# Finer-grained output stores for the last batch, with their completion semaphores and final wait counts

A Trainium2 kernel in raw Bass, reviewed for correctness before it was run.

## The reference

~~~python
import numpy as np
import jax
import jax.numpy as jnp
def _softmax(x, axis=-1):
    return jax.nn.softmax(x, axis=axis)
def _gelu(x):
    return jax.nn.gelu(x, approximate=True)
def _silu(x):
    return jax.nn.silu(x)
def _sigmoid(x):
    return jax.nn.sigmoid(x)
def _layernorm(x, axis=-1, eps=1e-05):
    m = jnp.mean(x, axis=axis, keepdims=True)
    v = jnp.var(x, axis=axis, keepdims=True)
    return (x - m) / jnp.sqrt(v + eps)
def _scatter_add(tgt, idx, src, axis=0):
    return tgt.at[idx].add(src)
def _segment_sum(src, seg, n):
    return jax.ops.segment_sum(src, seg, n)
kernel_name = 'mk_adaln_ffn_d1_seqx_r2_a01515'
def setup_inputs(seed: int=0):
    np.random.seed(seed)
    _w = jnp.asarray
    def _rec_inputs():
        import jax
        import jax.numpy as jnp
        _rk = jax.random.key(seed)
        x = -0.0002071 + 1 * jax.random.normal(jax.random.fold_in(_rk, 1), (16, 512, 512), jnp.float32)
        _lenS = 512 - jax.random.randint(jax.random.fold_in(_rk, 7), (16,), 0, max(1, 512 // 4) + 1, jnp.int32)
        _lenS2 = 512 - jax.random.randint(jax.random.fold_in(_rk, 8), (16,), 0, max(1, 512 // 4) + 1, jnp.int32)
        cond_8 = jax.random.uniform(jax.random.fold_in(_rk, 11), (16, 8), jnp.float32, 0.0, 0.983423)
        return (x, cond_8)
    x, cond_8 = _rec_inputs()
    def _L0_cond_setup():
        import jax, jax.numpy as jnp
        import numpy as np
        R = 16
        ALPHA = 32.0
        SCALING = ALPHA / R
        key = jax.random.key(seed)
        ks = jax.random.split(key, 6)
        B, T, C, O, E = (16, 750, 512, 512, 8)
        x = jax.random.normal(ks[0], (B, T, C), dtype=jnp.float32)
        w = jax.random.uniform(ks[1], (B, E), dtype=jnp.float32)
        W_base = jax.random.normal(ks[2], (O, C), dtype=jnp.float32) * 0.02
        b_base = jax.random.normal(ks[3], (O,), dtype=jnp.float32) * 0.02
        As = jax.random.normal(ks[4], (E, R, C), dtype=jnp.float32) * 0.02
        Bs = jax.random.normal(ks[5], (E, O, R), dtype=jnp.float32) * 0.02
        return {'x': x, 'w': w, 'W_base': W_base, 'b_base': b_base, 'As': As, 'Bs': Bs}
    _L0_cond_all = _L0_cond_setup()
    _L0_cond_in = {k: v for k, v in _L0_cond_all.items() if k in ('W_base', 'b_base', 'As', 'Bs')}
    del _L0_cond_all
    def _L0_ffn_setup():
        import jax, jax.numpy as jnp
        import numpy as np
        INT8_MAX = 127.0
        def _absmax_scale(x, axes):
            amax = jnp.max(jnp.abs(x), axis=axes, keepdims=True)
            return jnp.maximum(amax, 1e-12) / INT8_MAX
        key = jax.random.key(seed)
        k1, k2 = jax.random.split(key)
        lhs = jax.random.normal(k1, (4, 4096, 512), dtype=jnp.float32)
        rhs = jax.random.normal(k2, (512, 512), dtype=jnp.float32)
        return {'lhs': lhs, 'rhs': rhs}
    _L0_ffn_all = _L0_ffn_setup()
    _L0_ffn_in = {k: v for k, v in _L0_ffn_all.items() if k in ('rhs',)}
    del _L0_ffn_all
    return {'x': x, 'cond_8': cond_8, 'L0_cond_W_base': _L0_cond_in['W_base'], 'L0_cond_b_base': _L0_cond_in['b_base'], 'L0_cond_As': _L0_cond_in['As'], 'L0_cond_Bs': _L0_cond_in['Bs'], 'L0_ffn_rhs': _L0_ffn_in['rhs']}
def reference(x, cond_8, L0_cond_W_base, L0_cond_b_base, L0_cond_As, L0_cond_Bs, L0_ffn_rhs):
    import jax
    import jax.numpy as jnp
    def _L0_cond_ref(x, w, W_base, b_base, As, Bs):
        import jax, jax.numpy as jnp
        import numpy as np
        R = 16
        ALPHA = 32.0
        SCALING = ALPHA / R
        out = jnp.einsum('btc,oc->bto', x, W_base) + b_base
        h = jnp.einsum('btc,erc->bter', x, As)
        lora = jnp.einsum('bter,eor,be->bto', h, Bs, w)
        return out + lora * SCALING
    def _L0_ffn_ref(lhs, rhs):
        import jax, jax.numpy as jnp
        import numpy as np
        INT8_MAX = 127.0
        def _absmax_scale(x, axes):
            amax = jnp.max(jnp.abs(x), axis=axes, keepdims=True)
            return jnp.maximum(amax, 1e-12) / INT8_MAX
        lhs_scale = _absmax_scale(lhs, (2,))
        rhs_scale = _absmax_scale(rhs, (0,))
        q_lhs = jnp.clip(jnp.round(lhs / lhs_scale), -INT8_MAX, INT8_MAX).astype(jnp.int8)
        q_rhs = jnp.clip(jnp.round(rhs / rhs_scale), -INT8_MAX, INT8_MAX).astype(jnp.int8)
        acc = jax.lax.dot_general(q_lhs, q_rhs, (((2,), (0,)), ((), ())), preferred_element_type=jnp.int32)
        return acc.astype(jnp.float32) * lhs_scale * rhs_scale
    x = x + _L0_ffn_ref(_L0_cond_ref(x, cond_8, L0_cond_W_base, L0_cond_b_base, L0_cond_As, L0_cond_Bs), L0_ffn_rhs)
    return x
_drawn_inputs = setup_inputs
def setup_inputs(seed=0):
    import zlib
    import numpy as np
    out = dict(_drawn_inputs(seed))
    spreads = {}
    factors = {}
    for name, (base, spread) in spreads.items():
        noise = np.random.default_rng([zlib.crc32(name.encode()), seed]).standard_normal(out[name].shape)
        drawn = base * np.exp(spread * noise) if base else spread * noise
        out[name] = jnp.asarray(drawn.astype(out[name].dtype))
    for name, factor in factors.items():
        out[name] = (out[name] * factor).astype(out[name].dtype)
    return out
~~~

## The kernel before

This version passed the check below.

~~~python
import concourse.bass as bass
from concourse import mybir
from contextlib import ExitStack
P = 128
def adaln_ffn_kernel(nc, x, x_t, cond, w_base_t, bias, lora_a, lora_b, ffn_w_t, out):
    fp32, f32r, bf16 = mybir.dt.float32, mybir.dt.float32r, mybir.dt.bfloat16
    i16 = mybir.dt.int16
    ALU, ACT, AX = mybir.AluOpType, mybir.ActivationFunctionType, mybir.AxisListType
    B, TOK, C = x.shape
    ER = lora_a.shape[0]
    O = w_base_t.shape[1]
    N = ffn_w_t.shape[0]
    KC, KO, NB, NT = C // P, O // P, N // P, TOK // P
    PAIRS = B // 2
    TILES = B * NT
    PT = 2 * NT
    LORA_SCALE = 32.0 / 16
    INT8_MAX = 127.0
    TINY = 1e-12
    Q_OFF = 16384.0
    MAGIC = 1.5 * 2.0 ** 23
    assert ER == P and NT == KC == KO == NB == 4 and B % 2 == 0 and B >= 6
    ctx = ExitStack()
    with ctx:
        def sb(name, shape, dt=fp32):
            return ctx.enter_context(nc.sbuf_tensor(name, shape, dt))
        def pb(name, shape, dt=fp32):
            return ctx.enter_context(nc.psum_tensor(name, shape, dt))
        def sem(name):
            return ctx.enter_context(nc.semaphore(name))
        a_raw = sb("a_raw", [P, C])
        b_raw = sb("b_raw", [P, O])
        b_hi = sb("b_hi", [P, O], f32r)
        b_lo = sb("b_lo", [P, O], f32r)
        w_base = sb("w_base", [P, KC, O])
        bias_all = sb("bias_all", [P, O])
        cond_er = sb("cond_er", [P, B])
        ones = sb("ones", [P, P])
        ident = sb("ident", [P, P])
        ident_bf = sb("ident_bf", [P, P], bf16)
        warm = sb("warm", [P, O], bf16)
        f_raw = sb("f_raw", [P, NB, O])
        f_max = sb("f_max", [P, NB])
        f_step = sb("f_step", [P, NB])
        f_inv = sb("f_inv", [P, NB])
        f_round = sb("f_round", [P, NB, O])
        f_diag = sb("f_diag", [P, NB, P])
        f_scale = sb("f_scale", [P, N])
        f_q = sb("f_q", [P, KO, N], bf16)
        a_gated = sb("a_gated", [P, 2, C])
        a_hi = sb("a_hi", [P, 2, C], f32r)
        a_lo = sb("a_lo", [P, 2, C], f32r)
        w_first = sb("w_first", [P, KC, O])
        w_hi = sb("w_hi", [P, 2, KC, O], f32r)
        w_lo = sb("w_lo", [P, 2, KC, O], f32r)
        xt = sb("xt", [P, 2, KC, TOK])
        xt_hi = sb("xt_hi", [P, 2, KC, TOK], f32r)
        xt_lo = sb("xt_lo", [P, 2, KC, TOK], f32r)
        x_res = sb("x_res", [P, 2, NT, C])
        out_sb = sb("out_sb", [P, 2, NT, N])
        y_max = sb("y_max", [P, NT])
        y_scale = sb("y_scale", [P, NT])
        y_inv = sb("y_inv", [P, NT])
        q = sb("q", [P, 2, O])
        q_t = sb("q_t", [P, 2, KO, P], bf16)
        z = sb("z", [P, 2, N])
        w_ps = [pb(f"w_ps{i}", [P, O]) for i in range(2)]
        y_ps = [pb(f"y_ps{i}", [P, O]) for i in range(2)]
        t_ps = [pb(f"t_ps{i}", [P, O]) for i in range(2)]
        z_ps = [pb(f"z_ps{i}", [P, N]) for i in range(2)]
        a_in, b_in, cond_in, bias_in = (sem(n) for n in ("a_in", "b_in", "cond_in", "bias_in"))
        w_in = [sem(f"w_in{k}") for k in range(KC)]
        f_in = [sem(f"f_in{n}") for n in range(NB)]
        xt_first_in = [sem(f"xt_first_in{t}") for t in range(NT)]
        xt_in = [sem(f"xt_in{i}") for i in range(2)]
        x_in = [sem(f"x_in{i}") for i in range(2)]
        stored = [sem(f"stored{i}") for i in range(4)]
        warm_set = sem("warm_set")
        ones_set, ident_set, ident_bf_set = sem("ones_set"), sem("ident_set"), sem("ident_bf_set")
        b_hi_set, b_lo_set = sem("b_hi_set"), sem("b_lo_set")
        f_max_set, f_step_set, f_inv_set, f_round_set = (
            sem(n) for n in ("f_max_set", "f_step_set", "f_inv_set", "f_round_set"))
        f_transposed, f_q_set = sem("f_transposed"), sem("f_q_set")
        f_diag_set, f_spread, f_scale_set = sem("f_diag_set"), sem("f_spread"), sem("f_scale_set")
        a_gated_set, a_hi_set, a_lo_set = sem("a_gated_set"), sem("a_hi_set"), sem("a_lo_set")
        folded, w_eff_set, w_hi_set, w_lo_set = sem("folded"), sem("w_eff_set"), sem("w_hi_set"), sem("w_lo_set")
        xt_hi_set, xt_lo_set = sem("xt_hi_set"), sem("xt_lo_set")
        y_mm, y_set, y_max_set, y_scale_set, y_inv_set = (
            sem(n) for n in ("y_mm", "y_set", "y_max_set", "y_scale_set", "y_inv_set"))
        q_set, q_transposed, q_t_set = sem("q_set"), sem("q_transposed"), sem("q_t_set")
        z_mm, z_set, out_set = sem("z_mm"), sem("z_set"), sem("out_set")
        last_out_set, last_stored = sem("last_out_set"), [sem(f"last_stored{t}") for t in range(3)]
        block = ctx.enter_context(nc.Block())
        def wait(eng, s, n):
            if not isinstance(n, int) or n > 0:
                eng.wait_ge(s, n)
        def pairs(eng, body):
            body(0, True, False)
            with eng.Fori(1, PAIRS - 1) as i:
                body(i, False, False)
            body(PAIRS - 1, False, True)
        def a_chunk(t, s, k):
            return t[:, s, k * P:(k + 1) * P]
        @block.sync
        def _(sp):
            def load_xt(b, s):
                sp.dma_start(xt[:, s], x_t[bass.ds(b, 1)].rearrange("b (p k) t -> (b p) k t", k=KC)
                             ).then_inc(xt_in[s], 16)
            def load_x(b, s):
                sp.dma_start(x_res[:, s], x[bass.ds(b, 1)].rearrange("b (p t) c -> (b p) t c", t=NT)
                             ).then_inc(x_in[s], 16)
            def store(b, s, half):
                h = NT // 2
                dst = out[bass.ds(b, 1)].rearrange("b (p t) n -> (b p) t n", t=NT)
                sp.dma_start(dst[:, half * h:(half + 1) * h], out_sb[:, s, half * h:(half + 1) * h]
                             ).then_inc(stored[2 * s + half], 16)
            sp.dma_start(cond_er[:], cond).then_inc(cond_in, 16)
            sp.dma_start(a_raw[:], lora_a).then_inc(a_in, 16)
            sp.dma_start(b_raw[:], lora_b).then_inc(b_in, 16)
            def load_first_tile(t):
                src = x_t[0].rearrange("(p k) t -> p k t", k=KC)[:, :, t * P:(t + 1) * P]
                sp.dma_start(xt[:, 0, :, t * P:(t + 1) * P], src).then_inc(xt_first_in[t], 16)
            w_rows = w_base_t.rearrange("(p k) o -> p k o", k=KC)
            for k in range(KC):
                sp.dma_start(w_base[:, k], w_rows[:, k]).then_inc(w_in[k], 16)
                if k == 0:
                    load_first_tile(0)
            load_first_tile(1)
            sp.dma_start(bias_all[:], bias.unsqueeze(0).to_broadcast([P, O])).then_inc(bias_in, 16)
            load_first_tile(2)
            f_rows = ffn_w_t.rearrange("(n p) k -> n p k", p=P)
            for n in range(NB):
                sp.dma_start(f_raw[:, n], f_rows[n]).then_inc(f_in[n], 16)
            load_first_tile(3)
            load_xt(1, 1)
            load_x(0, 0)
            def pair(i, first, last):
                for s in range(2):
                    b = 2 * i + s
                    if not last:
                        wait(sp, xt_hi_set, NT * b + NT)
                        wait(sp, xt_lo_set, NT * b + NT)
                        if first and s == 0:
                            sp.wait_ge(y_mm, 1)
                        load_xt(b + 2, s)
                    if not (first and s == 0):
                        wait(sp, out_set, NT * b - NT // 2)
                        store(b - 1, 1 - s, 0)
                        wait(sp, out_set, NT * b)
                        store(b - 1, 1 - s, 1)
                    if not (last and s == 1):
                        load_x(b + 1, 1 - s)
            pairs(sp, pair)
            wait(sp, out_set, TILES - NT // 2)
            store(B - 1, 1, 0)
            last_rows = out[B - 1].rearrange("(p t) n -> p t n", t=NT)
            sp.wait_ge(out_set, TILES - 1)
            sp.dma_start(last_rows[:, NT - 2], out_sb[:, 1, NT - 2]).then_inc(last_stored[0], 16)
            for h in range(2):
                cols = slice(h * N // 2, (h + 1) * N // 2)
                sp.wait_ge(last_out_set, h + 1)
                sp.dma_start(last_rows[:, NT - 1, cols], out_sb[:, 1, NT - 1, cols]).then_inc(last_stored[1 + h], 16)
            for n, s in enumerate(stored):
                sp.wait_ge(s, 16 * (PAIRS if n < 3 else PAIRS - 1))
            for s in last_stored:
                sp.wait_ge(s, 16)
        @block.tensor
        def _(pe):
            def first_fold(k):
                wait(pe, w_eff_set, k - 1)
                nc.tensor.matmul(w_ps[k % 2][:], a_chunk(a_gated, 0, k), b_raw[:],
                                 start=True, stop=True).then_inc(folded, 1)
            def fold(f, s, k):
                wait(pe, w_lo_set, f - 1)
                ps = w_ps[k % 2]
                nc.tensor.matmul(ps[:], a_chunk(a_hi, s, k), b_hi[:], start=True, stop=False)
                nc.tensor.matmul(ps[:], a_chunk(a_hi, s, k), b_lo[:], start=False, stop=False)
                nc.tensor.matmul(ps[:], a_chunk(a_lo, s, k), b_hi[:], start=False, stop=True).then_inc(folded, 1)
            def first_product_chunk(k):
                pe.wait_ge(w_eff_set, k + 1)
                mm = nc.tensor.matmul(y_ps[0][:], xt[:, 0, k, 0:P], w_first[:, k],
                                      start=(k == 0), stop=(k == KC - 1))
                if k == KC - 1:
                    mm.then_inc(y_mm, 1)
            def product(j, b, s, t, by_tile):
                wait(pe, q_set, j - 1)
                if by_tile:
                    wait(pe, xt_hi_set, t + 1)
                    wait(pe, xt_lo_set, t + 1)
                new_chunks = t == (1 if by_tile else 0)
                ps = y_ps[t % 2]
                for k in range(KC):
                    hi = xt_hi[:, s, k, t * P:(t + 1) * P]
                    lo = xt_lo[:, s, k, t * P:(t + 1) * P]
                    if new_chunks:
                        wait(pe, w_hi_set, NT * b + k + 1)
                        if not by_tile:
                            wait(pe, xt_hi_set, NT * b + k + 1)
                    nc.tensor.matmul(ps[:], hi, w_hi[:, s, k], start=(k == 0), stop=False)
                    if new_chunks:
                        wait(pe, w_lo_set, NT * b + k + 1)
                    nc.tensor.matmul(ps[:], hi, w_lo[:, s, k], start=False, stop=False)
                    if new_chunks and not by_tile:
                        wait(pe, xt_lo_set, NT * b + k + 1)
                    mm = nc.tensor.matmul(ps[:], lo, w_hi[:, s, k], start=False, stop=(k == KC - 1))
                mm.then_inc(y_mm, 1)
            def halves(words):
                return words.bitcast(bf16).rearrange("p (c two) -> p c two", two=2)[:, :, 0]
            def transposes(j, t):
                wait(pe, q_set, j + 1)
                wait(pe, q_t_set, j - 1)
                to = t_ps[t % 2][:].bitcast(bf16)
                for k in range(KO):
                    tr = nc.tensor.transpose(to[:, k * P:(k + 1) * P], halves(q[:, t % 2])[:, k * P:(k + 1) * P],
                                             ident_bf[:])
                tr.then_inc(q_transposed, 1)
            def int8_product(j, t):
                wait(pe, q_t_set, j + 1)
                wait(pe, z_set, j - 1)
                for k in range(KO):
                    mm = nc.tensor.matmul(z_ps[t % 2][:], q_t[:, t % 2, k], f_q[:, k],
                                          start=(k == 0), stop=(k == KO - 1))
                mm.then_inc(z_mm, 1)
            def ffn_weights():
                for n in range(NB):
                    pe.wait_ge(f_round_set, n + 1)
                    for k in range(KO):
                        to = z_ps[k // 2][:].bitcast(bf16)[:, (k % 2) * N + n * P:(k % 2) * N + (n + 1) * P]
                        tr = nc.tensor.transpose(to, halves(f_round[:, n])[:, k * P:(k + 1) * P], ident_bf[:])
                tr.then_inc(f_transposed, 1)
                pe.wait_ge(f_diag_set, 1)
                pe.wait_ge(q_t_set, 1)
                nc.tensor.matmul(t_ps[0][:], ones[:], f_diag[:].rearrange("p n c -> p (n c)"),
                                 start=True, stop=True).then_inc(f_spread, 1)
            pe.wait_ge(warm_set, 1)
            for _ in range(8):
                nc.tensor.matmul(z_ps[0][:], warm[:, 0:P], warm[:], start=True, stop=True)
            pe.wait_ge(a_gated_set, 1)
            pe.wait_ge(b_in, 16)
            for k in range(3):
                first_fold(k)
            pe.wait_ge(xt_first_in[0], 16)
            first_product_chunk(0)
            first_fold(3)
            for k in range(1, KC):
                first_product_chunk(k)
            def pair(i, first, last):
                for s in range(2):
                    b = 2 * i + s
                    folds = not (last and s == 1)
                    for t in range(NT):
                        j = NT * b + t
                        n = NT * s + t
                        if folds and t == 0:
                            wait(pe, a_hi_set, b + 1)
                            wait(pe, a_lo_set, b + 1)
                        if first and n == 0:
                            pe.wait_ge(b_lo_set, 1)
                        if folds:
                            fold(NT * b + NT + t, 1 - s, t)
                        if not (first and n == 0):
                            product(j, b, s, t, first and s == 0)
                        if first and n == 2:
                            ffn_weights()
                        if last and n == PT - 1:
                            int8_product(j - 3, (t - 3) % NT)
                        if not (first and n < 1):
                            if first and n == 1:
                                pe.wait_ge(ident_bf_set, 1)
                            if first and n == 3:
                                pe.wait_ge(f_scale_set, 1)
                            transposes(j - 1, (t - 1) % NT)
                        if first and n == 3:
                            pe.wait_ge(f_q_set, 2)
                            int8_product(0, 0)
                        if not (first and n < 3 or last and n == PT - 2):
                            int8_product(j - 2, (t - 2) % NT)
            pairs(pe, pair)
            int8_product(TILES - 2, NT - 2)
            transposes(TILES - 1, NT - 1)
            pe.wait_ge(q_t_set, TILES)
            for h in range(2):
                for k in range(KO):
                    mm = nc.tensor.matmul(w_ps[h][:, 0:N // 2], q_t[:, (NT - 1) % 2, k],
                                          f_q[:, k, h * N // 2:(h + 1) * N // 2],
                                          start=(k == 0), stop=(k == KO - 1))
                mm.then_inc(z_mm, 1)
        @block.scalar
        def _(act):
            def gated_a_hi(b, s):
                wait(act, a_gated_set, b + 1)
                wait(act, folded, NT * b - NT)
                nc.scalar.copy(a_hi[:, s], a_gated[:, s]).then_inc(a_hi_set, 1)
            def weights_hi(f, s, k):
                wait(act, w_eff_set, f + 1)
                if k == 0:
                    wait(act, y_mm, f - NT)
                nc.scalar.copy(w_hi[:, s, k], w_ps[k % 2][:]).then_inc(w_hi_set, 1)
            def first_tokens_hi(t):
                act.wait_ge(xt_first_in[t], 16)
                nc.scalar.copy(xt_hi[:, 0, :, t * P:(t + 1) * P], xt[:, 0, :, t * P:(t + 1) * P]
                               ).then_inc(xt_hi_set, 2 if t == 1 else 1)
            def tokens_hi(i, s, k):
                if k == 0:
                    wait(act, xt_in[s], 16 * i + 16 * s)
                nc.scalar.copy(xt_hi[:, s, k], xt[:, s, k]).then_inc(xt_hi_set, 1)
            def quantize(j, t):
                wait(act, y_inv_set, j + 1)
                wait(act, q_transposed, j - 1)
                nc.scalar.activation(q[:, t % 2], y_ps[t % 2][:], ACT.Copy, bias=MAGIC + Q_OFF,
                                     scale=y_inv[:, t:t + 1]).then_inc(q_set, 1)
            def take_transposed(j, t):
                wait(act, q_transposed, j + 1)
                wait(act, z_mm, j - 1)
                nc.scalar.activation(q_t[:, t % 2].rearrange("p k c -> p (k c)"),
                                     t_ps[t % 2][:].bitcast(i16)[:, 0:O], ACT.Copy,
                                     bias=-Q_OFF).then_inc(q_t_set, 1)
            def quantize_ffn_weights():
                act.wait_ge(f_inv_set, 1)
                for n in range(NB):
                    nc.scalar.activation(f_round[:, n], f_raw[:, n], ACT.Copy, bias=MAGIC + Q_OFF,
                                         scale=f_inv[:, n:n + 1]).then_inc(f_round_set, 1)
            def take_ffn_weights():
                act.wait_ge(f_transposed, 1)
                nc.scalar.activation(f_q[:, 0:2].rearrange("p k n -> p (k n)"), z_ps[0][:].bitcast(i16),
                                     ACT.Copy, bias=-Q_OFF).then_inc(f_q_set, 1)
                act.wait_ge(f_spread, 1)
                nc.scalar.copy(f_scale[:], t_ps[0][:]).then_inc(f_scale_set, 1)
            act.wait_ge(b_in, 16)
            nc.scalar.copy(b_hi[:], b_raw[:]).then_inc(b_hi_set, 1)
            gated_a_hi(1, 1)
            for k in range(KC):
                act.wait_ge(w_eff_set, k + 1)
                nc.scalar.copy(w_hi[:, 0, k], w_first[:, k]).then_inc(w_hi_set, 1)
                if k == 2:
                    first_tokens_hi(1)
            for t in range(2, NT):
                first_tokens_hi(t)
            def pair(i, first, last):
                for s in range(2):
                    b = 2 * i + s
                    for t in range(NT):
                        j = NT * b + t
                        n = NT * s + t
                        if first and n == 0:
                            quantize(0, 0)
                        if not (first and n <= 1):
                            quantize(j - 1, (t - 1) % NT)
                        if not (last and s == 1):
                            weights_hi(j + NT, 1 - s, t)
                        if not (last and s == 1 or first and s == 0):
                            tokens_hi(i + s, 1 - s, t)
                        if not (first and n == 0):
                            take_transposed(j - 1, (t - 1) % NT)
                        if first and n == 1:
                            quantize_ffn_weights()
                        if t == 1 and not last:
                            gated_a_hi(b + 2, s)
                        if first and n == 2:
                            take_ffn_weights()
            pairs(act, pair)
            quantize(TILES - 1, NT - 1)
            take_transposed(TILES - 1, NT - 1)
        @block.vector
        def _(dve):
            def gate_a(b, s):
                wait(dve, a_lo_set, b - 2)
                if isinstance(b, int) and b == 2:
                    dve.wait_ge(folded, NT)
                nc.vector.tensor_scalar(a_gated[:, s], a_raw[:], cond_er[:, bass.ds(b, 1)], LORA_SCALE,
                                        ALU.mult, ALU.mult).then_inc(a_gated_set, 1)
            def first_weights(k):
                dve.wait_ge(w_in[k], 16)
                dve.wait_ge(folded, k + 1)
                nc.vector.tensor_tensor(w_first[:, k], w_ps[k % 2][:], w_base[:, k], ALU.add).then_inc(w_eff_set, 1)
            def first_weights_lo(k):
                dve.wait_ge(w_hi_set, k + 1)
                nc.vector.tensor_tensor(w_lo[:, 0, k], w_first[:, k], w_hi[:, 0, k].bitcast(fp32),
                                        ALU.subtract).then_inc(w_lo_set, 1)
            def weights(f, k):
                wait(dve, folded, f + 1)
                nc.vector.tensor_tensor(w_ps[k % 2][:], w_ps[k % 2][:], w_base[:, k], ALU.add).then_inc(w_eff_set, 1)
            def weights_lo(f, s, k):
                wait(dve, w_hi_set, f + 1)
                nc.vector.tensor_tensor(w_lo[:, s, k], w_ps[k % 2][:], w_hi[:, s, k].bitcast(fp32),
                                        ALU.subtract).then_inc(w_lo_set, 1)
            def rows(j, t):
                wait(dve, y_mm, j + 1)
                nc.vector.tensor_tensor(y_ps[t % 2][:], y_ps[t % 2][:], bias_all[:], ALU.add).then_inc(y_set, 1)
                wait(dve, y_set, j + 1)
                nc.vector.tensor_reduce(y_max[:, t:t + 1], y_ps[t % 2][:], AX.X, ALU.max,
                                        apply_absolute_value=True).then_inc(y_max_set, 1)
                wait(dve, y_max_set, j + 1)
                nc.vector.tensor_scalar(y_scale[:, t:t + 1], y_max[:, t:t + 1], TINY, 1.0 / INT8_MAX,
                                        ALU.max, ALU.mult).then_inc(y_scale_set, 1)
                wait(dve, y_scale_set, j + 1)
                nc.vector.reciprocal(y_inv[:, t:t + 1], y_scale[:, t:t + 1]).then_inc(y_inv_set, 1)
            def dequantize(j, t):
                if isinstance(j, int) and j == 0:
                    dve.wait_ge(f_scale_set, 1)
                wait(dve, z_mm, j + 1)
                wait(dve, out_set, j - 1)
                nc.vector.scalar_tensor_tensor(z[:, t % 2], z_ps[t % 2][:], y_scale[:, t:t + 1], f_scale[:],
                                               ALU.mult, ALU.mult).then_inc(z_set, 1)
            def ffn_max(n):
                dve.wait_ge(f_in[n], 16)
                nc.vector.tensor_reduce(f_max[:, n:n + 1], f_raw[:, n], AX.X, ALU.max,
                                        apply_absolute_value=True).then_inc(f_max_set, 1)
            def ffn_scales():
                dve.wait_ge(f_max_set, NB)
                nc.vector.tensor_scalar(f_step[:], f_max[:], TINY, 1.0 / INT8_MAX, ALU.max, ALU.mult
                                        ).then_inc(f_step_set, 1)
                dve.wait_ge(f_step_set, 1)
                nc.vector.reciprocal(f_inv[:], f_step[:]).then_inc(f_inv_set, 1)
            nc.vector.memset(warm[:], 1.0).then_inc(warm_set, 1)
            dve.wait_ge(cond_in, 16)
            dve.wait_ge(a_in, 16)
            gate_a(0, 0)
            gate_a(1, 1)
            for k in range(KC):
                first_weights(k)
                if k:
                    first_weights_lo(k - 1)
            first_weights_lo(KC - 1)
            dve.wait_ge(bias_in, 16)
            def pair(i, first, last):
                for s in range(2):
                    b = 2 * i + s
                    for t in range(NT):
                        j = NT * b + t
                        n = NT * s + t
                        if first and n == 0:
                            ffn_max(0)
                            rows(0, 0)
                            weights(NT, 0)
                            ffn_max(1)
                            weights_lo(NT, 1, 0)
                            ffn_max(2)
                            weights(NT + 1, 1)
                            ffn_max(3)
                            ffn_scales()
                            continue
                        if not (last and s == 1 or first and n == 1):
                            weights(j + NT, t)
                        if last and n == PT - 1:
                            rows(j, t)
                        if first and n == 4:
                            dequantize(0, 0)
                        if not (first and n < 4):
                            dequantize(j - 3, (t - 3) % NT)
                        if t == 1 and not last:
                            gate_a(b + 2, s)
                        if not (last and s == 1):
                            weights_lo(j + NT, 1 - s, t)
                        if not (last and n == PT - 1):
                            rows(j, t)
                        if first and n == 2:
                            dve.wait_ge(f_transposed, 1)
                            nc.vector.tensor_scalar_add(f_q[:, 2:4].rearrange("p k n -> p (k n)"),
                                                        z_ps[1][:].bitcast(i16), -Q_OFF).then_inc(f_q_set, 1)
                        if first and s == 0:
                            for k in ((), (0, 1), (2, 3), ())[t]:
                                dve.wait_ge(xt_in[1], 16)
                                dve.wait_ge(xt_hi_set, NT)
                                nc.vector.tensor_copy(xt_hi[:, 1, k], xt[:, 1, k]).then_inc(xt_hi_set, 1)
            pairs(dve, pair)
            for j in range(TILES - 3, TILES - 1):
                dequantize(j, j % NT)
            dve.wait_ge(out_set, TILES - 2)
            dve.wait_ge(x_in[1], 16 * PAIRS)
            dve.wait_ge(stored[3], 16 * (PAIRS - 1))
            t = NT - 1
            for h in range(2):
                cols = slice(h * N // 2, (h + 1) * N // 2)
                dve.wait_ge(z_mm, TILES + h)
                nc.vector.scalar_tensor_tensor(z[:, t % 2, cols], w_ps[h][:, 0:N // 2], y_scale[:, t:t + 1],
                                               f_scale[:, cols], ALU.mult, ALU.mult).then_inc(z_set, 1)
                dve.wait_ge(z_set, TILES + h)
                nc.vector.tensor_tensor(out_sb[:, 1, t, cols], z[:, t % 2, cols], x_res[:, 1, t, cols], ALU.add
                                        ).then_inc(last_out_set, 1)
        @block.gpsimd
        def _(pool):
            def gated_a_lo(b, s):
                wait(pool, a_hi_set, b)
                nc.gpsimd.tensor_tensor(a_lo[:, s], a_gated[:, s], a_hi[:, s].bitcast(fp32),
                                        ALU.subtract).then_inc(a_lo_set, 1)
            def tokens_lo(f, s, k):
                wait(pool, xt_hi_set, f + 1)
                nc.gpsimd.tensor_tensor(xt_lo[:, s, k], xt[:, s, k], xt_hi[:, s, k].bitcast(fp32),
                                        ALU.subtract).then_inc(xt_lo_set, 1)
            def add_residual(j, i, s, t):
                if t == 0:
                    wait(pool, x_in[s], 16 * i + 16)
                if t % 2 == 0:
                    wait(pool, stored[2 * s + t // 2], 16 * i)
                wait(pool, z_set, j + 1)
                nc.gpsimd.tensor_tensor(out_sb[:, s, t], z[:, t % 2], x_res[:, s, t], ALU.add).then_inc(out_set, 1)
            nc.gpsimd.memset(ones[:], 1.0).then_inc(ones_set, 1)
            pool.wait_ge(ones_set, 1)
            nc.gpsimd.affine_select(out=ident[:], in_=ones[:], compare_op=ALU.is_equal, fill=0.0, base=0,
                                    pattern=[[-1, P]], channel_multiplier=1).then_inc(ident_set, 1)
            pool.wait_ge(ident_set, 1)
            nc.gpsimd.tensor_copy(ident_bf[:], ident[:]).then_inc(ident_bf_set, 1)
            def first_tokens_lo(t):
                pool.wait_ge(xt_hi_set, t + 1)
                nc.gpsimd.tensor_tensor(xt_lo[:, 0, :, t * P:(t + 1) * P], xt[:, 0, :, t * P:(t + 1) * P],
                                        xt_hi[:, 0, :, t * P:(t + 1) * P].bitcast(fp32),
                                        ALU.subtract).then_inc(xt_lo_set, 2 if t == 1 else 1)
            pool.wait_ge(b_hi_set, 1)
            nc.gpsimd.tensor_tensor(b_lo[:], b_raw[:], b_hi[:].bitcast(fp32), ALU.subtract).then_inc(b_lo_set, 1)
            gated_a_lo(1, 1)
            for t in range(1, NT):
                first_tokens_lo(t)
            pool.wait_ge(f_step_set, 1)
            nc.gpsimd.tensor_tensor(f_diag[:], ident[:].unsqueeze(1).to_broadcast([P, NB, P]),
                                    f_step[:].unsqueeze(2).to_broadcast([P, NB, P]), ALU.mult).then_inc(f_diag_set, 1)
            def pair(i, first, last):
                for s in range(2):
                    b = 2 * i + s
                    for t in range(NT):
                        j = NT * b + t
                        n = NT * s + t
                        if first and s == 0:
                            for k in ((), (), (0, 1), (2, 3))[t]:
                                tokens_lo(NT + k, 1, k)
                        elif not (last and s == 1):
                            tokens_lo(j + NT, 1 - s, t)
                        if t == 2 and not last:
                            gated_a_lo(b + 2, s)
                        if first and n == 4:
                            add_residual(0, 0, 0, 0)
                        if not (first and n < 4):
                            ps = s if t == 3 else 1 - s
                            pi = i if (s == 1 or t == 3) else i - 1
                            add_residual(j - 3, pi, ps, (t - 3) % NT)
            pairs(pool, pair)
            for t in range(1, NT - 1):
                add_residual(TILES - NT + t, PAIRS - 1, 1, t)
def kernel(x, cond_8, L0_cond_W_base, L0_cond_b_base, L0_cond_As, L0_cond_Bs, L0_ffn_rhs):
    import numpy as np
    import concourse.bacc as bacc
    from concourse import mybir
    from concourse.bass_utils import run_bass_kernel_spmd
    x = np.asarray(x)
    b, tok, c = x.shape
    e, r, _ = L0_cond_As.shape
    o = L0_cond_W_base.shape[0]
    p = 128
    arrays = {
        "x_in_dram": x,
        "x_t_dram": x.reshape(b, p, tok // p, c).transpose(0, 3, 2, 1).reshape(b, c, tok),
        "cond_dram": np.broadcast_to(np.asarray(cond_8).T[:, None, :], (e, r, b)).reshape(e * r, b),
        "w_base_t_dram": np.asarray(L0_cond_W_base).T,
        "bias_dram": np.asarray(L0_cond_b_base),
        "lora_a_dram": np.asarray(L0_cond_As).reshape(e * r, p, c // p).transpose(0, 2, 1).reshape(e * r, c),
        "lora_b_dram": np.asarray(L0_cond_Bs).transpose(0, 2, 1).reshape(e * r, o),
        "ffn_w_t_dram": np.asarray(L0_ffn_rhs).T,
    }
    arrays = {k: np.ascontiguousarray(v) for k, v in arrays.items()}
    nc = bacc.Bacc("TRN2", target_bir_lowering=False, num_devices=1)
    ins = [nc.dram_tensor(k, v.shape, mybir.dt.from_np(v.dtype), kind="ExternalInput").ap()
           for k, v in arrays.items()]
    out = nc.dram_tensor("out_dram", (b, tok, L0_ffn_rhs.shape[1]), mybir.dt.float32, kind="ExternalOutput").ap()
    adaln_ffn_kernel(nc, *ins, out)
    res = run_bass_kernel_spmd(nc, [arrays], core_ids=[0])
    return res.results[0]["out_dram"]
~~~

## The change

The last batch's first two output tiles used to leave in one half-batch store that waited for both of them. Each of the first three tiles now leaves on its own as soon as its residual add is done, and the fourth still leaves in two column halves. Each tail store gets its own completion semaphore, and the closing waits on `stored` are adjusted to the new number of stores. The aim is to start the tail's DMA earlier and shorten the end of the kernel.

~~~diff
--- before.py
+++ after.py
@@ -88,9 +88,9 @@
         y_mm, y_set, y_max_set, y_scale_set, y_inv_set = (
             sem(n) for n in ("y_mm", "y_set", "y_max_set", "y_scale_set", "y_inv_set"))
         q_set, q_transposed, q_t_set = sem("q_set"), sem("q_transposed"), sem("q_t_set")
         z_mm, z_set, out_set = sem("z_mm"), sem("z_set"), sem("out_set")
-        last_out_set, last_stored = sem("last_out_set"), [sem(f"last_stored{t}") for t in range(3)]
+        last_out_set, last_stored = sem("last_out_set"), [sem(f"last_stored{t}") for t in range(NT + 1)]
         block = ctx.enter_context(nc.Block())
         def wait(eng, s, n):
             if not isinstance(n, int) or n > 0:
                 eng.wait_ge(s, n)
@@ -150,19 +150,19 @@
                         store(b - 1, 1 - s, 1)
                     if not (last and s == 1):
                         load_x(b + 1, 1 - s)
             pairs(sp, pair)
-            wait(sp, out_set, TILES - NT // 2)
-            store(B - 1, 1, 0)
             last_rows = out[B - 1].rearrange("(p t) n -> p t n", t=NT)
-            sp.wait_ge(out_set, TILES - 1)
-            sp.dma_start(last_rows[:, NT - 2], out_sb[:, 1, NT - 2]).then_inc(last_stored[0], 16)
+            for t in range(NT - 1):
+                sp.wait_ge(out_set, TILES - NT + t + 1)
+                sp.dma_start(last_rows[:, t], out_sb[:, 1, t]).then_inc(last_stored[t], 16)
             for h in range(2):
                 cols = slice(h * N // 2, (h + 1) * N // 2)
                 sp.wait_ge(last_out_set, h + 1)
-                sp.dma_start(last_rows[:, NT - 1, cols], out_sb[:, 1, NT - 1, cols]).then_inc(last_stored[1 + h], 16)
+                sp.dma_start(last_rows[:, NT - 1, cols], out_sb[:, 1, NT - 1, cols]
+                             ).then_inc(last_stored[NT - 1 + h], 16)
             for n, s in enumerate(stored):
-                sp.wait_ge(s, 16 * (PAIRS if n < 3 else PAIRS - 1))
+                sp.wait_ge(s, 16 * (PAIRS if n < 2 else PAIRS - 1))
             for s in last_stored:
                 sp.wait_ge(s, 16)
         @block.tensor
         def _(pe):
~~~

## The check

The check is the build for the chip, then a run in the instruction-level simulator with its race detector on. The run must end, and the outputs must be finite and agree with the reference within bounds. The ways it can end:

A. it passes
B. a data race: two accesses to the same memory (SBUF, PSUM or DRAM) that nothing orders, a PSUM bank conflict among them
C. a semaphore race: a wait that different increments can meet, or an increment or clear that is not ordered with a wait and can change what the wait sees
D. deadlock or hang: instructions wait on each other for ever, whether the build finds the cycle, the simulator stops, or the run times out
E. NaN or inf turns up in an output or on the way
F. wrong values: finite, but they differ from the reference by more than the check allows
G. a read of memory that was never written or still holds another tile's data, or an access out of bounds
H. the build refuses the kernel: no space, an operand or instruction that the hardware rules do not allow, or a check of the builder such as low-precision accumulation
I. the chip stops the program with an error

## The review, before the run

Numbers used below: B = 16, PAIRS = 8, NT = 4, TILES = 64. The change touches only the SP tail and the length of `last_stored`.

**`stored` counts (the place that deserves the least trust).** In the pair body, batch b stores batch b − 1 in slot `1 - s`, except when `first and s == 0`.
- This covers batches 0 to 14.
- Slot 0 takes batches 0, 2, …, 14, which is 8 stores per half. `stored[0]` and `stored[1]` end at 128.
- Slot 1 takes batches 1, 3, …, 13, which is 7 stores per half. `stored[2]` and `stored[3]` end at 112.
- The removed `store(B - 1, 1, 0)` was the eighth increment of `stored[2]`. The final wait `PAIRS if n < 2 else PAIRS - 1` asks for 128, 128, 112, 112, which matches. Leaving `n < 3` would have hung.

**Other waiters on `stored[2]` and `stored[3]`.**
- Pool's `add_residual` waits for `16 * i` at t = 0 and t = 2. For the last batch i = 7, so it needs 112. Batch 13's stores supply this from the first half (s = 0) of the last pair.
- DVE's `dve.wait_ge(stored[3], 16 * (PAIRS - 1))` also needs 112.
- Neither waiter needed the removed increment.

**`out_set` against the new waits.**
- Only Pool's `add_residual` increments it, once per tile and in tile order.
- In the pair loop Pool adds tiles 0 to 60, since j − 3 with j = 63 gives 60. The tail `range(1, NT - 1)` adds tiles 61 and 62, so the final value is 63.
- SP waits for `TILES - NT + t + 1`, which is 61, 62, 63 for t = 0, 1, 2. Tile 60 is the 61st add, so each wait covers exactly the tile that is stored. All three values are reached.
- The fourth tile comes from DVE under `last_out_set`, with waits for 1 and 2 and two increments.

**`last_stored`.** The list has NT + 1 = 5 entries. Indices 0, 1, 2 come from the tile loop, and `NT - 1 + h` gives 3 and 4. Each entry gets one DMA of 16 and one wait for 16. No two DMAs share an entry, so a wait cannot be met by partial completions of another store.

**SBUF ordering.** The DMA of `out_sb[:, 1, t]` reads while Pool or DVE may be writing a later t. Tiles are separate 2 KiB ranges in each partition. Nothing overwrites slot 1 after batch 15. Batch 15's writes wait for batch 13's stores as before.

**DRAM ordering.** `last_rows[:, t]` with "(p t) n -> p t n" gives row 4p + t, the same row mapping as `store`. The five destinations are disjoint and together cover all of `out[B - 1]`. The earlier version already ran interleaved destinations of this form concurrently (`last_rows[:, NT - 2]` and the column halves).

**Deadlock.** SP blocks on 61 after issuing batch 14's stores. No engine other than SP waits for a store of batch 15. DVE's `dequantize` for tiles 61 and 62 needs `out_set` at 60 and 61, which Pool supplies without SP. DVE's final `x_in[1]` wait of 128 is met by eight loads issued before the tail. No cycle exists.

**Shapes and build.** Each tile store is [128, 512] fp32 to [128, 512] fp32, the same form as the former `NT - 2` store, and it is issued from SP. Semaphores rise from 63 to 65; the Trainium skill's overview page gives 256 per NeuronCore. `NT` is defined before the list is built, and the loop variable `t` in the SP function clashes with nothing, because `load_first_tile` takes its own parameter.

**Numerics and initialisation.** No arithmetic changes, and every stored tile is written before its wait is met. PSUM is not touched.

Chances: A 97%, B 0.7%, C 0.5%, D 0.8%, E 0.1%, F 0.3%, G 0.2%, H 0.3%, I 0.1%.

Forecast: A

## The result

The version passed the check.

## Which parts matter

Each of these was run through the same check:

- the change without its part at lines 92 to 92 (from `last_out_set, last_stored = sem("last_out_set"), [sem(f"last_stored{t}`) of the kernel before: was refused by the build ("IndexError: list index out of range /   line 564, in kernel: adaln_ffn_kernel(nc, *ins, out) /   line 104, in adaln_ffn_kernel: @block.sync")
- the change without its part at lines 154 to 158 (from `wait(sp, out_set, TILES - NT // 2)`) of the kernel before: deadlocked ("DeadlockException: Deadlock detected! / simulate(): machine quiescent with 5 timeline(s) still parked — deadlock: /   core 0 I-180: parked on SemWait { wait: SyncWait { sync_type: semaphore, id: 161, ant_name: Some("last_stored1"), wait_mode: sem_ge_imm, wait_value: Some(16), wait_reg: None }, receive_overhead_ns: 0 }")
- the change without its part at lines 162 to 164 (from `sp.dma_start(last_rows[:, NT - 1, cols], out_sb[:, 1, NT - 1, cols]).t`) of the kernel before: deadlocked ("DeadlockException: Deadlock detected! / simulate(): machine quiescent with 5 timeline(s) still parked — deadlock: /   core 0 I-181: parked on SemWait { wait: SyncWait { sync_type: semaphore, id: 122, ant_name: Some("stored2"), wait_mode: sem_ge_imm, wait_value: Some(128), wait_reg: None }, receive_overhead_ns: 0 }")

## Why

The change alters three linked things in SP's code: how many stores leave in the tail, which semaphore each one increments, and what the closing loop waits for. It holds because the three agree. Each of the three runs with a part left out breaks that agreement, and each is caught.

**The closing count on `stored`.** In the pair body, `store(b - 1, 1 - s, ...)` runs for every b except the first, so it covers batches 0 to 14. Slot 0 takes the 8 even batches, so `stored[0]` and `stored[1]` end at 128. Slot 1 takes the 7 odd batches 1 to 13, so `stored[2]` and `stored[3]` end at 112. The removed `store(B - 1, 1, 0)` had been the eighth increment of `stored[2]`. The new line `16 * (PAIRS if n < 2 else PAIRS - 1)` asks for 128, 128, 112 and 112.

With lines 162 to 164 left out, the old `n < 3` stays and the run stops on "stored2" at 128. The waiter is SP's closing loop. Every SP line that could raise `stored[2]` stands before it in the code and has already been issued, so the last 16 never come.

**One increment for each entry of `last_stored`.** The tile loop uses entries 0, 1 and 2, and the halves use `last_stored[NT - 1 + h]`, entries 3 and 4. The closing loop waits for 16 on all five. With lines 154 to 158 left out, the tail raises only entry 0 and the halves raise 3 and 4. Entry 1 has no producer, and the run parks on "last_stored1". With the list left at three entries, the index 3 gives the IndexError while the kernel is built.

**Reading `out_sb` after it is written.** `add_residual` is the only code that increments `out_set`, in tile order, and it reaches 63. SP waits for `TILES - NT + t + 1`, which is 61, 62 and 63, before it stores tiles 60, 61 and 62. The fourth tile waits on `last_out_set`, which DVE raises after each half. A wait one lower would let the DMA read a tile whose add nothing orders before it. A wait one higher would ask for 64 on the third tile and never return. Neither slip was run.

**Reuse of the output slot.** Batch 15's adds wait for 112 on `stored[2]` and `stored[3]`, which batch 13's stores supply. The removed increment was therefore needed only by the closing loop. No engine waits for a store of batch 15 except SP at the end.

**What the evidence does not settle.** The run without lines 162 to 164 changes two things, the entry used by the halves and the closing count, and it stops at the second. Keeping `last_stored[1 + h]` alone was not run. By the code it would put two stores on each of entries 1 and 2 and leave 3 and 4 with none. No time is shown, so whether the tail became shorter is open.

## On a chip

The pass shows order and values in the simulator, but not whether smaller stores end sooner: the Trainium skill's DMA page gives a DMA a roughly fixed cost near 2 µs, a fit made on DMAs issued from GpSimd while these are issued from SP, and no timing is shown. The same page says a DMA's data has landed only at the full 16, and that two DMAs in flight should not share a semaphore; by the code, the tail meets both conditions with one entry and one wait for 16 per store. No chip run is shown.

## The review in hindsight

The forecast of A was right. The deciding step was the count of stores per slot: 8 for slot 0 and 7 for slot 1 once `store(B - 1, 1, 0)` is gone, set against the new closing waits. The review named this as the place to trust least and wrote "Leaving `n < 3` would have hung", which the run without lines 162 to 164 confirms on the same semaphore and value. Its matching of the five `last_stored` entries to five stores is borne out by the runs without line 92 and without lines 154 to 158. It also checked the other waiters on `stored[2]` and `stored[3]`, which is what shows that the lost increment mattered only at the end. No real flaw shows.

## What to carry to other kernels

When a store is split or moved to other semaphores, recount the final value of every semaphore that gained or lost an increment, and compare it with every waiter, the closing waits included. The old closing count on `stored[2]` is where the run without lines 162 to 164 hung. Where a list of semaphores is waited on as a whole, check each entry's producers against the value its wait asks for, since a waited-on entry without a producer parks the kernel for ever and an index past the list stops the build.
